# Router logits: high and low weight parts packed into one stationary matrix and summed in the turn, plus looser pacing of the expert weight loads

A Trainium2 kernel in raw Bass, reviewed for correctness before it was run.

## The reference

~~~python
import numpy as np
import jax
import jax.numpy as jnp
def _softmax(x, axis=-1):
    return jax.nn.softmax(x, axis=axis)
def _gelu(x):
    return jax.nn.gelu(x, approximate=True)
def _silu(x):
    return jax.nn.silu(x)
def _sigmoid(x):
    return jax.nn.sigmoid(x)
def _layernorm(x, axis=-1, eps=1e-05):
    m = jnp.mean(x, axis=axis, keepdims=True)
    v = jnp.var(x, axis=axis, keepdims=True)
    return (x - m) / jnp.sqrt(v + eps)
def _scatter_add(tgt, idx, src, axis=0):
    return tgt.at[idx].add(src)
def _segment_sum(src, seg, n):
    return jax.ops.segment_sum(src, seg, n)
kernel_name = 'mk_macaron_d1_jaxref_r8_9a9d88'
def setup_inputs(seed: int=0):
    np.random.seed(seed)
    _w = jnp.asarray
    def _L0_attn_setup():
        import jax, jax.numpy as jnp
        import numpy as np
        B, T, C = (2, 256, 256)
        NH, NKV, HD = (16, 8, 32)
        SOFTCAP = 50.0
        ROPE_BASE = 10000.0
        def _rotate_half(x):
            x1, x2 = (x[..., :x.shape[-1] // 2], x[..., x.shape[-1] // 2:])
            return jnp.concatenate((-x2, x1), axis=-1)
        def _rope_cos_sin(t, head_dim, dtype):
            inv_freq = 1.0 / ROPE_BASE ** (jnp.arange(0, head_dim, 2, dtype=jnp.int32).astype(jnp.float32) / head_dim)
            pos = jnp.arange(t, dtype=jnp.float32)
            freqs = pos[:, None] * inv_freq[None, :]
            emb = jnp.concatenate((freqs, freqs), axis=-1)
            return (jnp.cos(emb).astype(dtype)[None, None], jnp.sin(emb).astype(dtype)[None, None])
        key = jax.random.key(seed)
        ks = jax.random.split(key, 5)
        s = 0.02
        return {'X': jax.random.normal(ks[0], (B, T, C), dtype=jnp.float32), 'Wq': jax.random.normal(ks[1], (C, NH * HD), dtype=jnp.float32) * s, 'Wk': jax.random.normal(ks[2], (C, NKV * HD), dtype=jnp.float32) * s, 'Wv': jax.random.normal(ks[3], (C, NKV * HD), dtype=jnp.float32) * s, 'Wo': jax.random.normal(ks[4], (NH * HD, C), dtype=jnp.float32) * s}
    _L0_attn_in = _L0_attn_setup()
    def _L0_ffn_setup():
        import jax, jax.numpy as jnp
        import numpy as np
        B, S, H = (2, 256, 256)
        E, K, F = (32, 4, 176)
        FS = 704
        EPS = 1e-06
        CAP = 128
        key = jax.random.key(seed)
        ks = jax.random.split(key, 10)
        s = 0.02
        return {'hidden_states': jax.random.normal(ks[0], (B, S, H), jnp.float32), 'w_norm': 1.0 + 0.02 * jax.random.normal(ks[1], (H,), jnp.float32), 'w_router': s * jax.random.normal(ks[2], (H, E), jnp.float32), 'w_gate': s * jax.random.normal(ks[3], (E, H, F), jnp.float32), 'w_up': s * jax.random.normal(ks[4], (E, H, F), jnp.float32), 'w_down': s * jax.random.normal(ks[5], (E, F, H), jnp.float32), 'sw_gate': s * jax.random.normal(ks[6], (H, FS), jnp.float32), 'sw_up': s * jax.random.normal(ks[7], (H, FS), jnp.float32), 'sw_down': s * jax.random.normal(ks[8], (FS, H), jnp.float32), 'w_shared_gate': s * jax.random.normal(ks[9], (H, 1), jnp.float32)}
    _L0_ffn_in = _L0_ffn_setup()
    _d = {'L0_attn_X': _L0_attn_in['X'], 'L0_attn_Wq': _L0_attn_in['Wq'], 'L0_attn_Wk': _L0_attn_in['Wk'], 'L0_attn_Wv': _L0_attn_in['Wv'], 'L0_attn_Wo': _L0_attn_in['Wo'], 'L0_ffn_w_norm': _L0_ffn_in['w_norm'], 'L0_ffn_w_router': _L0_ffn_in['w_router'], 'L0_ffn_w_gate': _L0_ffn_in['w_gate'], 'L0_ffn_w_up': _L0_ffn_in['w_up'], 'L0_ffn_w_down': _L0_ffn_in['w_down'], 'L0_ffn_sw_gate': _L0_ffn_in['sw_gate'], 'L0_ffn_sw_up': _L0_ffn_in['sw_up'], 'L0_ffn_sw_down': _L0_ffn_in['sw_down'], 'L0_ffn_w_shared_gate': _L0_ffn_in['w_shared_gate']}
    _x0 = _d['L0_attn_X']
    _d['L0_attn_X'] = jax.random.normal(jax.random.fold_in(jax.random.key(seed), 1), (16, 256, 256), dtype=_x0.dtype)
    del _x0
    return _d
def reference(L0_attn_X, L0_attn_Wq, L0_attn_Wk, L0_attn_Wv, L0_attn_Wo, L0_ffn_w_norm, L0_ffn_w_router, L0_ffn_w_gate, L0_ffn_w_up, L0_ffn_w_down, L0_ffn_sw_gate, L0_ffn_sw_up, L0_ffn_sw_down, L0_ffn_w_shared_gate):
    def _L0_attn_ref(X, Wq, Wk, Wv, Wo):
        import jax, jax.numpy as jnp
        import numpy as np
        B, T, C = (2, 256, 256)
        NH, NKV, HD = (16, 8, 32)
        SOFTCAP = 50.0
        ROPE_BASE = 10000.0
        def _rotate_half(x):
            x1, x2 = (x[..., :x.shape[-1] // 2], x[..., x.shape[-1] // 2:])
            return jnp.concatenate((-x2, x1), axis=-1)
        def _rope_cos_sin(t, head_dim, dtype):
            inv_freq = 1.0 / ROPE_BASE ** (jnp.arange(0, head_dim, 2, dtype=jnp.int32).astype(jnp.float32) / head_dim)
            pos = jnp.arange(t, dtype=jnp.float32)
            freqs = pos[:, None] * inv_freq[None, :]
            emb = jnp.concatenate((freqs, freqs), axis=-1)
            return (jnp.cos(emb).astype(dtype)[None, None], jnp.sin(emb).astype(dtype)[None, None])
        b, t, c = X.shape
        n_rep = NH // NKV
        q = (X @ Wq).reshape(b, t, NH, HD).transpose(0, 2, 1, 3)
        k = (X @ Wk).reshape(b, t, NKV, HD).transpose(0, 2, 1, 3)
        v = (X @ Wv).reshape(b, t, NKV, HD).transpose(0, 2, 1, 3)
        cos, sin = _rope_cos_sin(t, HD, X.dtype)
        q = q * cos + _rotate_half(q) * sin
        k = k * cos + _rotate_half(k) * sin
        k = jnp.repeat(k, n_rep, axis=1)
        v = jnp.repeat(v, n_rep, axis=1)
        scale = 256.0 ** (-0.5)
        att = jnp.einsum('bhqd,bhkd->bhqk', q, k) * scale
        att = SOFTCAP * jnp.tanh(att / SOFTCAP)
        causal = jnp.tril(jnp.ones((t, t), dtype=bool))
        att = jnp.where(causal[None, None], att, -jnp.inf)
        att = jax.nn.softmax(att, axis=-1)
        y = jnp.einsum('bhqk,bhkd->bhqd', att, v)
        y = y.transpose(0, 2, 1, 3).reshape(b, t, NH * HD)
        return y @ Wo
    def _L0_ffn_ref(hidden_states, w_norm, w_router, w_gate, w_up, w_down, sw_gate, sw_up, sw_down, w_shared_gate):
        import jax, jax.numpy as jnp
        import numpy as np
        B, S, H = (2, 256, 256)
        E, K, F = (32, 4, 176)
        FS = 704
        EPS = 1e-06
        CAP = 128
        inp = hidden_states
        xf = inp.astype(jnp.float32)
        var = jnp.mean(xf * xf, axis=-1, keepdims=True)
        x = (w_norm * (xf * jax.lax.rsqrt(var + EPS))).astype(inp.dtype)
        Bq, Sq, Hq = x.shape
        x = x.reshape(-1, Hq)
        T = Bq * Sq
        logits = x @ w_router
        probs = jax.nn.softmax(logits.astype(jnp.float32), axis=-1)
        w_topk, sel = jax.lax.top_k(probs, K)
        w_topk = w_topk.astype(x.dtype)
        flat_e = sel.reshape(-1)
        order = jnp.argsort(flat_e)
        sorted_e = flat_e[order]
        counts = jnp.zeros((E,), jnp.int32).at[flat_e].add(1)
        starts = jnp.cumsum(counts) - counts
        pos = jnp.arange(T * K) - starts[sorted_e]
        tok = order // K
        valid = pos < CAP
        dest = jnp.where(valid, pos, CAP)
        buf = jnp.zeros((E, CAP + 1, Hq), x.dtype).at[sorted_e, dest].set(x[tok])
        buf = buf[:, :CAP]
        g = jnp.einsum('ech,ehf->ecf', buf, w_gate)
        u = jnp.einsum('ech,ehf->ecf', buf, w_up)
        y = jnp.einsum('ecf,efh->ech', jax.nn.silu(g) * u, w_down)
        wv = w_topk.reshape(-1)[order] * valid.astype(x.dtype)
        gath = y[sorted_e, jnp.minimum(pos, CAP - 1)]
        out = jnp.zeros((T, Hq), x.dtype).at[tok].add(gath * wv[:, None])
        sh = jax.nn.silu(x @ sw_gate) * (x @ sw_up) @ sw_down
        sh = jax.nn.sigmoid(x @ w_shared_gate) * sh
        out = out + sh
        return inp + out.reshape(Bq, Sq, Hq)
    x = L0_attn_X
    x = x + 0.5 * _L0_ffn_ref(_layernorm(x, axis=-1), L0_ffn_w_norm, L0_ffn_w_router, L0_ffn_w_gate, L0_ffn_w_up, L0_ffn_w_down, L0_ffn_sw_gate, L0_ffn_sw_up, L0_ffn_sw_down, L0_ffn_w_shared_gate)
    x = x + _L0_attn_ref(_layernorm(x, axis=-1), L0_attn_Wq, L0_attn_Wk, L0_attn_Wv, L0_attn_Wo)
    x = x + 0.5 * _L0_ffn_ref(_layernorm(x, axis=-1), L0_ffn_w_norm, L0_ffn_w_router, L0_ffn_w_gate, L0_ffn_w_up, L0_ffn_w_down, L0_ffn_sw_gate, L0_ffn_sw_up, L0_ffn_sw_down, L0_ffn_w_shared_gate)
    return x
_drawn_inputs = setup_inputs
def setup_inputs(seed=0):
    import zlib
    import numpy as np
    out = dict(_drawn_inputs(seed))
    spreads = {}
    factors = {'L0_attn_Wq': 8.0,
     'L0_attn_Wk': 8.0,
     'L0_attn_Wv': 3.769,
     'L0_attn_Wo': 3.772,
     'L0_ffn_w_norm': 8.0,
     'L0_ffn_w_router': 8.0,
     'L0_ffn_w_gate': 8.0,
     'L0_ffn_w_up': 8.0,
     'L0_ffn_w_down': 8.0,
     'L0_ffn_sw_gate': 6.956,
     'L0_ffn_sw_up': 6.87,
     'L0_ffn_sw_down': 6.856,
     'L0_ffn_w_shared_gate': 8.0}
    for name, (base, spread) in spreads.items():
        noise = np.random.default_rng([zlib.crc32(name.encode()), seed]).standard_normal(out[name].shape)
        drawn = base * np.exp(spread * noise) if base else spread * noise
        out[name] = jnp.asarray(drawn.astype(out[name].dtype))
    for name, factor in factors.items():
        out[name] = (out[name] * factor).astype(out[name].dtype)
    return out
~~~

## The kernel before

This version passed the check below.

Parts that the change does not touch are left out, as marked.

~~~python
from contextlib import ExitStack
import numpy as np
import concourse.bass as bass
from concourse import mybir
P = 128
F32 = mybir.dt.float32
F32R = mybir.dt.float32r
BF16 = mybir.dt.bfloat16
I32 = mybir.dt.int32
U32 = mybir.dt.uint32
ALU = mybir.AluOpType
ACT = mybir.ActivationFunctionType
AX = mybir.AxisListType
SEQS, SEQ, C = 16, 256, 256
T = SEQS * SEQ
KC = C // P
HEADS, KV_HEADS, HD = 16, 8, 32
REP = HEADS // KV_HEADS
E, TOPK, FE = 32, 4, 176
FS = 704
CAP = 128
LN_EPS, RMS_EPS = 1e-5, 1e-6
BLK = 512
NB = T // BLK
TJ = BLK // P
MT = 6
LAST = FS - 5 * P
GU = 2 * MT - 1
RW = E + 2
PAD = P
UNDERFLOW = -104.0
SOFTCAP = 50.0
QK_SCALE = 256.0 ** -0.5
FD = FE // 2
HELD_W = 4
HELD_D = 3
HELD_ROWS = 6
HELD_Y = 4
HELD_X = 4
ZW = C + E
HELD_F = 3
STORES = (2,) * (HELD_X - 1) + (TJ, 1)
LAST_ORDER = (2, 3, 0, 1)
TILES = T // P
WARM = 36
# ... lines 46 to 55 left out
def wait_apart(engine, sem, value, marks):
    engine.wait_ge(sem, value)
    engine.sem_inc(marks, 1)
def split_matmul(nc, out, w_hi, w_lo, x_hi, x_lo, first, last):
    nc.tensor.matmul(out, w_hi, x_hi, start=first, stop=False)
    nc.tensor.matmul(out, w_lo, x_hi, start=False, stop=False)
    return nc.tensor.matmul(out, w_hi, x_lo, start=False, stop=last)
class SharedWeights:
# ... lines 64 to 91 left out
    def load_down(self, sp):
        sp.dma_start(self.down[:, 0:MT - 1, :], self.ins["sw_down"][0:(MT - 1) * P, :].rearrange("(c p) n -> p c n", p=P)
                     ).then_inc(self.down_loaded, 16)
        for at in (slice(0, LAST), slice(LAST, P)):
            sp.dma_start(self.down[at, MT - 1, :], self.ins["sw_down"][(MT - 1) * P:FS, :]).then_inc(self.down_loaded, 16)
    def gate_up_split(self, engine):
        engine.wait_ge(self.lo_made, self.gu_total)
    def high_gate_up(self, act, first, behind):
        for n in range(first, behind):
            hi, lo, raw = self.gu_splits[n]
            if n < 2:
                act.wait_ge((self.gate_loaded, self.up_loaded)[n], 16)
            act.copy(hi, raw).then_inc(self.hi_made, 1)
    def high_down(self, pool):
        pool.wait_ge(self.down_loaded, 48)
        pool.tensor_copy(self.m.down_hi[:], self.down[:]).then_inc(self.down_hi_made, 1)
    def low_gate_up(self, dve, first, behind):
        for n in range(first, behind):
            hi, lo, raw = self.gu_splits[n]
            dve.wait_ge(self.hi_made, n + 1)
            dve.tensor_tensor(lo, raw, hi.bitcast(F32), ALU.subtract).then_inc(self.lo_made, 1)
    def low_down(self, dve):
        dve.wait_ge(self.down_hi_made, 1)
        for hi, lo, raw in self.down_splits:
            dve.tensor_tensor(lo, raw, hi.bitcast(F32), ALU.subtract).then_inc(self.lo_made, 1)
        dve.tensor_copy(self.m.down_lo[LAST:P, MT - 1, :], self.m.zeros[LAST:P, 0:C]).then_inc(self.lo_made, 1)
class AttentionWeights:
# ... lines 119 to 152 left out
    def high_part(self, act, n):
        if n == 0:
            act.wait_ge(self.loaded, 16 * self.n_loads)
        hi, lo, raw = self.splits[n]
        act.copy(hi, raw).then_inc(self.hi_made, 1)
    def low_part(self, dve, n):
        hi, lo, raw = self.splits[n]
        dve.wait_ge(self.hi_made, n + 1)
        dve.tensor_tensor(lo, raw, hi.bitcast(F32), ALU.subtract)
class Front:
# ... lines 163 to 189 left out
    def load_first(self, sp, begun):
        for half, signal in enumerate((begun, self.x_loaded[0])):
            at = slice(2 * half, 2 * half + 2)
            sp.dma_start(self.blocks[0][:, at], self.src[0:BLK, :].rearrange("(j p) c -> p j c", p=P)[:, at]
                         ).then_inc(signal, 16)
    def step(self, dve, ins, apart=False):
        ins.then_inc(self.stat, 1)
        self.steps += 1
# ... lines 198 to 209 left out
    def variances(self, dve, b, ins):
# ... lines 211 to 218 left out
        self.step(dve, dve.tensor_tensor(var_in[:, q, 1, :], var_in[:, q, 1, :], var, ALU.mult))
        dve.tensor_scalar(var_in[:, q, 1, :], var_in[:, q, 1, :], RMS_EPS, None, ALU.add).then_inc(self.vars_ready, 1)
    def scales(self, pool, b):
        q = b % HELD_F
# ... lines 223 to 231 left out
        pool.tensor_tensor(self.base_shift[:, q], self.back[:, q], self.half[:, q], ALU.mult)
        pool.tensor_scalar(self.base_scale[:, q], self.half[:, q], 1.0, None, ALU.add).then_inc(self.base_scales_ready, 1)
def setup(nc, m, ins, front, weights, scratch, sem):
    raw_router = scratch[:, 0, 0:KC * P].rearrange("p (k n) -> p k n", k=KC)
# ... lines 236 to 247 left out
    def on_sync(sp):
        front.load_first(sp, begun)
        sp.wait_ge(made, 1)
        sp.dma_start(raw_router[:, :, 0:E], ins["w_router"].rearrange("(k p) n -> p k n", p=P)).then_inc(loaded, 16)
        sp.dma_start(raw_router[:, :, E:E + 1], ins["w_sgate"].rearrange("(k p) n -> p k n", p=P),
                     allow_slow_non_contiguous=True).then_inc(loaded, 16)
        for k in range(KC):
            sp.dma_start(m.w_norm[:, k:k + 1], ins["w_norm"][k * P:(k + 1) * P].rearrange("(p a) -> p a", a=1),
                         allow_slow_non_contiguous=True).then_inc(loaded, 16)
        sp.dma_start(m.w_norm_pairs[:], ins["w_norm"].rearrange("(p k) -> p k", k=KC)).then_inc(loaded, 16)
        front.load(sp, 1)
# ... lines 259 to 264 left out
    def on_gpsimd(pool):
        pool.memset(raw_router, 0.0).then_inc(made, 1)
        pool.memset(zeros[:], 0.0).then_inc(made, 1)
        pool.iota(iota_i, [[1, E]], base=0, channel_multiplier=0).then_inc(made, 1)
        pool.iota(slot_i, [[1, P]], base=0, channel_multiplier=0).then_inc(made, 1)
        pool.iota(part_i, [[0, 1]], base=0, channel_multiplier=1).then_inc(made, 1)
        pool.memset(m.ident[:], 0.0).then_inc(made, 1)
        pool.memset(m.upto[:], 1.0).then_inc(made, 1)
        pool.memset(m.earlier[:], 0.0).then_inc(made, 1)
        pool.memset(m.neg_half[:], -0.5).then_inc(made, 1)
        pool.memset(m.ones_f[:], 1.0).then_inc(made, 1)
        pool.wait_ge(made, 10)
        for g in range(4):
            at = slice(g * TILES, (g + 1) * TILES)
            pool.memset(m.earlier[at, at], 1.0).then_inc(made, 1)
        pool.wait_ge(made, 14)
        pool.affine_select(out=m.ident[:], in_=m.ident[:], compare_op=ALU.not_equal, fill=1.0, base=0,
                           pattern=[[-1, P]], channel_multiplier=1).then_inc(constants, 1)
        pool.affine_select(out=m.upto[:], in_=m.upto[:], compare_op=ALU.is_ge, fill=0.0, base=0,
                           pattern=[[1, P]], channel_multiplier=-1).then_inc(constants, 1)
        pool.affine_select(out=m.earlier[:], in_=m.earlier[:], compare_op=ALU.is_gt, fill=0.0, base=0,
                           pattern=[[1, P]], channel_multiplier=-1).then_inc(constants, 1)
        front.scales(pool, 0)
    def on_scalar(act):
        act.wait_ge(loaded, (3 + KC) * 16)
        act.copy(m.router_hi[:], raw_router).then_inc(hi_made, 1)
    def on_vector(dve):
        dve.wait_ge(made, 5)
        dve.tensor_copy(m.iota_e[:], iota_i)
        dve.tensor_copy(m.slot_f[:], slot_i)
        dve.tensor_copy(m.part_f[:], part_i)
        dve.tensor_scalar(m.pad_f[:], part_i, T + 1.0, None, ALU.add)
        dve.tensor_scalar(tile_i, part_i, TILES - 1, None, ALU.bitwise_and).then_inc(tile_made, 1)
        dve.wait_ge(tile_made, 1)
        dve.tensor_scalar(m.tile_f[:], tile_i, 1.0, None, ALU.add)
        dve.wait_ge(begun, 16)
        for j in range(TJ):
            if j == TJ // 2:
                dve.wait_ge(front.x_loaded[0], 16)
            last = dve.bn_stats(front.stats[:, j, :], front.blocks[0][:, j, :])
        front.variances(dve, 0, last)
        dve.wait_ge(hi_made, 1)
        dve.tensor_tensor(m.router_lo[:], raw_router, m.router_hi[:].bitcast(F32), ALU.subtract).then_inc(router_made, 1)
    def on_tensor(pe, spare):
        pe.wait_ge(constants, 1)
        for n in range(WARM):
            nc.tensor.transpose(spare, m.ident[:], m.ident[:])
        pe.wait_ge(constants, 3)
    def router_split(pe):
        pe.wait_ge(router_made, 1)
    def rows_cleared(pool):
        pool.wait_ge(cleared, 3 * 16)
    begin = Stage([])
    begin.on_sync, begin.on_gpsimd, begin.on_tensor = on_sync, on_gpsimd, on_tensor
    begin.on_scalar, begin.on_vector = on_scalar, on_vector
    begin.router_split, begin.rows_cleared = router_split, rows_cleared
    return begin
def ffn(nc, m, tag, acc, front, ins, attention_next=False):
    ctx = ExitStack()
    with ctx:
        def sb(name, shape, dt, scope=ctx):
            return scope.enter_context(nc.sbuf_tensor(f"{name}_{tag}", shape, dt))
        def psum(name, shape):
            return ctx.enter_context(nc.psum_tensor(f"{name}_{tag}", shape, F32))
        signals = []
        begun = {}
        def sem(name, total=0):
            if name not in m.shared:
                m.shared[name] = (nc.alloc_semaphore(name=name), total)
# ... lines 334 to 343 left out
        ROUTES = ((0, 1, 2), (2, 3, 4), (4, 5, 6), (6, 7, None))
        MERGED = 4
        LEAD = 16
        EARLY = 3
        HALVES, THIRDS = 2, 3
        PIECES = GU * HALVES + TJ * THIRDS
        LAST_PIECE = (NB - MERGED) * PIECES
        COMBINED = NB - 1
        SPLITS_FROM = LEAD + 5 * E // 2
        COMBINE_AT = [LAST_PIECE - 12, LAST_PIECE - 9, LAST_PIECE - 7]
# ... lines 354 to 468 left out
        combined = sem("combined", COMBINED - MERGED)
        w_gu_loaded = [sem(f"w_gu_loaded{n}", 32 * (E // HELD_W)) for n in range(HELD_W)]
        w_down_loaded = [sem(f"w_down_loaded{n}", 16 * len(range(n, E, HELD_D))) for n in range(HELD_D)]
        w_down_hi_made = sem("w_down_hi_made", E)
        w_down_lo_made = sem("w_down_lo_made", E)
        gathered = [sem(f"gathered{n}", 16 * len(range(n, E, HELD_ROWS))) for n in range(HELD_ROWS)]
        xT_ready = sem("xT_ready", E)
        xT_copied = sem("xT_copied", E)
        gu_done = sem("gu_done", E)
        silu_done = sem("silu_done", E)
        prod_done = sem("prod_done", E)
        prodT_ready = sem("prodT_ready", E)
        prodT_hi_ready = sem("prodT_hi_ready", E)
        prodT_lo_ready = sem("prodT_lo_ready", E)
        y_ready = sem("y_ready", E)
        y_scaled = sem("y_scaled", E)
        added = sem("added", 16 * E)
        weights_due = sem("weights_due", E - HELD_W)
        def block_rows(dram, b):
            return dram[b * BLK:(b + 1) * BLK, :].rearrange("(j p) c -> p j c", p=P)
        def held(b):
            return {MERGED - 1: HELD_X, NB - 1: HELD_X - 1}.get(b, b % HELD_X)
        def down_bank(b, j):
            if b < NB - 1:
                return down[j // 2][:, j % 2, :]
            return (down[0][:, 0, :], down[1][:, 0, :], gu[2][:, 0:C], small[:, 0:C])[j]
        def gu_bank(b, c):
            return gu[c % 3] if b < MERGED else gu[c % 2]
        def listed(r):
            bank = gu[2] if r == 1 else small
            return bank[:].rearrange("p (n t) -> p n t", t=P)
        def piece_of(p):
            return MERGED + p // PIECES, p % PIECES
# ... lines 502 to 505 left out
        def product_at(i):
            if i == GU * HALVES - 1:
                return MT - 1
            return (i - 3) // 4 if i < GU * HALVES and i % 4 == 3 else None
        pe, act, dve = nc.tensor, nc.scalar, nc.vector
        def turn(r):
            at_least(pe, lT_taken, r)
            for j in range(TJ):
                reached(pe, z_ready, TJ * r + j + 1)
                for k in range(KC):
                    last = nc.tensor.transpose(zT[k][:, j * P:(j + 1) * P], z[:, r % 2, j, k * P:(k + 1) * P], m.ident[:])
                    if j == TJ - 1:
                        last.then_inc(zT_ready, 1)
        def first_router():
            for k in range(KC):
                reached(pe, hi_ready, k + 1)
                nc.tensor.matmul(down[0][:].rearrange("p j c -> p (j c)"), m.router_hi[:, k, :], x_hi[0][:, k, :],
                                 start=k == 0, stop=False)
                nc.tensor.matmul(down[0][:].rearrange("p j c -> p (j c)"), m.router_lo[:, k, :], x_hi[0][:, k, :],
                                 start=False, stop=False)
            for k in range(KC):
                reached(pe, lo_ready, k + 1)
                last = nc.tensor.matmul(down[0][:].rearrange("p j c -> p (j c)"), m.router_hi[:, k, :], x_lo[0][:, k, :],
                                        start=False, stop=k == KC - 1)
            last.then_inc(lT_ready, 1)
        def router(r):
            h = held(r)
            for k in range(KC):
                reached(pe, lo_ready, KC * r + k + 1)
                last = split_matmul(nc, zT[0][:], m.router_hi[:, k, :], m.router_lo[:, k, :], x_hi[h][:, k, :],
                                    x_lo[h][:, k, :], k == 0, k == KC - 1)
            last.then_inc(lT_ready, 1)
        def make_z(r, pieces=range(TJ)):
            q, h = r % 2, r % HELD_F
            reached(act, front.scales_ready, r + 1)
            at_least(act, zT_ready, KC * (r - 1))
            at_least(act, z_stored[q], 16 * (r // 2))
            for j in pieces:
                nc.scalar.activation(z[:, q, j, :], front.blocks[h][:, j, :], ACT.Identity,
                                     bias=front.z_shift[:, h, j:j + 1],
                                     scale=front.z_scale[:, h, j:j + 1]).then_inc(z_ready, 1)
        def x_hi_parts(r):
            h = held(r)
            if MERGED <= r < NB - 1:
                reached(act, gu_ready, GU * (r - MERGED + 1))
            for k in range(KC):
                reached(act, zT_ready, r * KC + k + 1)
                nc.scalar.activation(x_hi[h][:, k, :], zT[k][:], ACT.Copy, scale=m.w_norm[:, k:k + 1]).then_inc(hi_ready, 1)
        def x_lo_parts(r):
            for k in range(KC):
                reached(dve, hi_ready, r * KC + k + 1)
                dve.scalar_tensor_tensor(out=x_lo[held(r)][:, k, :], in0=zT[k][:], scalar=m.w_norm[:, k:k + 1],
                                         in1=x_hi[held(r)][:, k, :].bitcast(F32), op0=ALU.mult,
                                         op1=ALU.subtract).then_inc(lo_ready, 1)
        def input_split(pe):
            reached(pe, lo_ready, KC)
        def on_sync(sp, before, following):
# ... lines 563 to 598 left out
            def load_gate_up(e):
                for half, name in enumerate(("w_gate", "w_up")):
                    sp.dma_start(w_gu[:, e % HELD_W, half, :, :], ins[name][e].rearrange("(p k) f -> p k f", k=KC)
                                 ).then_inc(w_gu_loaded[e % HELD_W], 16)
            def load_down(e):
                at_least(sp, w_down_lo_made, e - HELD_D + 1)
# ... lines 605 to 636 left out
            for b in range(MERGED):
                slot(b, *ROUTES[b])
                if b == 0 and attention_weights:
                    attention_weights.load_projections(sp, weights)
            store_base(NB - 1)
            reached(sp, out_stored[HELD_X], 16)
            for q in range(2):
                reached(sp, z_stored[q], 16 * (NB // 2))
                reached(sp, probs_stored[q], 16 * (NB // 2))
            load_down(0)
            load_down(1)
            reached(sp, gathered[1], 16)
            load_down(2)
            load_gate_up(EARLY)
            for e in range(HELD_W, E):
                reached(sp, weights_due, e - HELD_W + 1)
                load_down(e - 1)
                reached(sp, gu_done, e - HELD_W + 1)
                load_gate_up(e)
            load_down(E - 1)
            if attention_weights:
                for n in range(4):
                    reached(sp, gu_done, E - 3 + n)
                    attention_weights.load_output(sp, n)
            reached(sp, added, 16 * E)
            if following:
                for b in range(2):
                    following.load_norm(sp, b)
            for b in range(MERGED, NB):
                reload(b)
            if following:
# ... lines 668 to 677 left out
        def on_gpsimd(pool, before, following):
            def make_base(r):
# ... lines 680 to 683 left out
                for j in range(TJ):
                    pool.tensor_scalar(base[held(r)][:, j, :], front.blocks[q][:, j, :], front.base_scale[:, q, j:j + 1],
                                       front.base_shift[:, q, j:j + 1], ALU.mult, ALU.add).then_inc(base_ready, 1)
            def gather(e):
                n = e % HELD_ROWS
                reached(pool, lists_ready, e // 4 + 1)
                at_least(pool, y_scaled, e - HELD_ROWS + 1)
                pool.indirect_dma_start(
                    out=gathered_rows[:, n, :], out_offset=None, in_=m.z_rows,
                    in_offset=bass.IndirectOffsetOnAxis(ap=slots[:, e:e + 1], axis=0),
                    bounds_check=last_row, oob_is_err=False).then_inc(gathered[n], 16)
            def add(e):
                at_least(pool, added, 16 * e)
                reached(pool, y_scaled, e + 1)
                pool.indirect_dma_start(
                    out=acc, out_offset=bass.IndirectOffsetOnAxis(ap=slots[:, e:e + 1], axis=0),
                    in_=y[:, e % HELD_Y, :], in_offset=None, compute_op=ALU.add,
                    bounds_check=last_row, oob_is_err=True).then_inc(added, 16)
            last_row = pool.to_reg(T + PAD - 1)
            if begin:
# ... lines 704 to 721 left out
                front.scales(pool, r)
            for r in range(NB - 2, NB):
                make_base(r)
            for q in range(2):
                reached(pool, z_stored[q], 16 * (NB // 2))
                reached(pool, probs_stored[q], 16 * (NB // 2))
            if begin:
                begin.rows_cleared(pool)
            for e in range(HELD_ROWS):
                gather(e)
            for b in range(MERGED):
                reached(pool, out_stored[held(b)], 16)
            reached(pool, base_stored, 16 * (NB - MERGED))
            for e in range(E):
                add(e)
                if e + HELD_W < E:
                    pool.memset(tick[:, e:e + 1], 0.0).then_inc(weights_due, 1)
                if e + HELD_ROWS < E:
                    gather(e + HELD_ROWS)
        def on_tensor(pe, before, following):
            def turn_logits(r):
                reached(pe, lT_taken, r + 1)
                at_least(pe, counted, r)
                for j in range(TJ):
                    last = nc.tensor.transpose(logits[:, j, :], logitsT[0:RW, j * P:(j + 1) * P], m.ident[0:RW, 0:RW])
                last.then_inc(logits_ready, 1)
            def count(r):
                reached(pe, chosen_ready, r + 1)
                for k in range(TOPK):
                    last = nc.tensor.matmul(upto[:], chosen[:, k * TJ:(k + 1) * TJ, :].rearrange("p j e -> p (j e)"),
                                            m.upto[:], start=k == 0, stop=k == TOPK - 1)
                last.then_inc(pos_ready, 1)
            def tile_starts():
                reached(pe, counted, NB)
                reached(pe, rank_loaded, 16 * 4)
                nc.tensor.matmul(starts, m.earlier[:], rank[:, :, P - 1], start=True, stop=True).then_inc(starts_ready, 1)
            def find(r):
                reached(pe, in_tile_ready, 1)
                at_least(pe, lists_ready, r if r > 2 else r - 1)
                for n in range(4):
                    g, e = divmod(r * 4 + n, E8)
                    at = slice(g * TILES, (g + 1) * TILES)
                    last = nc.tensor.matmul(listed(r)[:, n, :], in_tile[at, e, :], rank[at, e, :], start=True, stop=True)
                last.then_inc(listed_ready, 1)
            def gate_up(b, c, k):
# ... lines 767 to 939 left out
                if e < E - 8 and e % 4 == 0:
                    find(2 + e // 4)
                for p in third_piece:
                    piece(p)
            for p in range(behind_experts, LAST_PIECE):
                piece(p)
                if p == behind_experts:
                    down_expert(E - 1)
                if following:
                    following.tensor_beside(pe, LAST_PIECE - p)
        def on_scalar(act, before, following):
            def take_logits(r):
                reached(act, lT_ready, r + 1)
                at_least(act, logits_ready, r)
                bank = zT[0][:] if before or r > 0 else down[0][:].rearrange("p j c -> p (j c)")
                nc.scalar.copy(logitsT[0:RW, :], bank[0:RW, :]).then_inc(lT_taken, 1)
            def exponentials(r):
                reached(act, top_ready, r + 1)
                at_least(act, probs_ready, r)
                nc.scalar.activation(exps[:], d[:], ACT.Exp).then_inc(exps_ready, 1)
                nc.scalar.activation(exp_gate[:], gate_in[:], ACT.Exp, scale=-1.0).then_inc(exps_ready, 1)
                at_least(act, warmed, r)
                nc.scalar.activation(warm[:], m.w_norm[:, 0:1], ACT.Silu).then_inc(warmed, 1)
            def silu_of(b, mt):
                reached(act, gu_ready, b * GU + 2 * mt + 1)
                at_least(act, prod_ready, b * MT + mt - 1)
                bank = gu_bank(b, 2 * mt)
                if mt < MT - 1:
                    nc.scalar.activation(silu[:, mt % 2, :], bank[:], ACT.Silu).then_inc(silu_ready, 1)
                else:
                    nc.scalar.activation(silu[LAST:P, mt % 2, :], bank[0:LAST, :], ACT.Silu).then_inc(silu_ready, 1)
            def a_hi_part(b, mt):
                reached(act, prod_ready, b * MT + mt + 1)
                at_least(act, down_ready, 2 * b)
                rows_ = slice(0, P if mt < MT - 1 else LAST)
                nc.scalar.copy(a_hi[rows_, mt, :], act_gu[rows_, mt % 2, :]).then_inc(a_hi_ready, 1)
            def first_slot(f, r, s):
                silu_of(0, 0)
# ... lines 978 to 1077 left out
            def high_products(e):
                reached(act, prodT_ready, e + 1)
                at_least(act, y_ready, e)
                nc.scalar.copy(prodT_hi[:], prodT_ps).then_inc(prodT_hi_ready, 1)
            def high_down(e):
                reached(act, w_down_loaded[e % HELD_D], 16 * (e // HELD_D + 1))
                at_least(act, y_ready, e - 1)
                nc.scalar.copy(w_down_hi[:, e % 2], w_down[:, e % HELD_D]).then_inc(w_down_hi_made, 1)
            def scale(e):
                if e == 0:
# ... lines 1088 to 1132 left out
        def on_vector(dve, before, following):
            def step(ins_, apart=False):
                front.step(dve, ins_, apart)
            def statistics(r):
# ... lines 1137 to 1197 left out
            def list_tokens(r):
# ... lines 1199 to 1204 left out
                dve.scalar_tensor_tensor(out=slots[:, r * 4:(r + 1) * 4], in0=token[:, s], scalar=-float(P),
                                         in1=local[:, s], op0=ALU.add, op1=ALU.add).then_inc(lists_ready, 1)
            def list_experts(r):
                list_places(r)
# ... lines 1209 to 1220 left out
            def a_lo_part(b, mt):
                reached(dve, a_hi_ready, b * MT + mt + 1)
                if mt < MT - 1:
                    dve.tensor_tensor(a_lo[:, mt, :], act_gu[:, mt % 2, :], a_hi[:, mt, :].bitcast(F32),
                                      ALU.subtract).then_inc(a_lo_ready, 1)
                else:
                    dve.tensor_tensor(a_hi[LAST:P, mt, :], act_gu[0:LAST, mt % 2, :], a_hi[0:LAST, mt, :].bitcast(F32),
                                      ALU.subtract).then_inc(a_lo_ready, 1)
            def outputs(b, half):
                h = held(b)
# ... lines 1231 to 1238 left out
                for j in (2 * half, 2 * half + 1):
                    if b == NB - 1:
                        reached(dve, down_ready, 2 * b + LAST_ORDER.index(j) + 1)
                    if b < MERGED or b == NB - 1:
                        under = base[h] if b < MERGED else back[b - MERGED]
                        dve.scalar_tensor_tensor(out=base[h][:, j, :], in0=down_bank(b, j), scalar=half_gate[:, b, j:j + 1],
                                                 in1=under[:, j, :], op0=ALU.mult, op1=ALU.add).then_inc(out_ready, 1)
                    else:
                        dve.tensor_scalar(base[h][:, j, :], down_bank(b, j), half_gate[:, b, j:j + 1], None,
                                          ALU.mult).then_inc(out_ready, 1)
            def combine(b):
                reached(dve, reloaded[b - MERGED], 16)
                dve.tensor_tensor(base[held(b)], base[held(b)], back[b - MERGED], ALU.add).then_inc(combined, 1)
            def first_slot(f, r, s):
                top_experts(f)
# ... lines 1254 to 1403 left out
            def low_products(e):
                reached(dve, prodT_hi_ready, e + 1)
                dve.tensor_tensor(prodT_lo[:], prodT_ps, prodT_hi[:].bitcast(F32), ALU.subtract).then_inc(prodT_lo_ready, 1)
            def low_down(e):
                reached(dve, w_down_hi_made, e + 1)
# ... lines 1409 to 1463 left out
def attention(nc, m, src, dst, before):
    ctx = ExitStack()
    with ctx:
        def sb(name, shape, dt):
            return ctx.enter_context(nc.sbuf_tensor(f"{name}_at", shape, dt))
        def psum(name, shape):
            return ctx.enter_context(nc.psum_tensor(f"{name}_at", shape, F32))
        signals = []
        def sem(name):
            signals.append(nc.alloc_semaphore(name=f"{name}_at"))
            return signals[-1]
        QT = SEQ // P
        GROUPS = 2
        UNITS = GROUPS * QT
        PIECES = 3
        JH = 4
        PIECE_BANK = (1, 0, 0, 1)
        W = REP * SEQ
        HELD = 6
# ... lines 1483 to 1499 left out
        BLOCKS = W // HD
# ... lines 1501 to 1629 left out
        def output(b):
# ... lines 1631 to 1642 left out
            last.then_inc(out_ready, 1)
        def tensor_slot(b, q, behind=True, ahead=True, further=True, following=None):
            score_unit(b, q, 0)
            if behind:
# ... lines 1647 to 1693 left out
        def aT_hi_part(b):
            act.wait_ge(aT_ready, b + 1)
            at_least(act, piece_ready, 4 * b)
            nc.scalar.copy(aT_hi[:], pj[0][:]).then_inc(aT_hi_ready, 1)
        def copy_v(b, q):
            act.wait_ge(piece_ready, 4 * b + 4)
            at_least(act, pv_done, UNITS * (b - 1))
            nc.scalar.copy(v[:, q], pj[PIECE_BANK[3]][:]).then_inc(v_copied, 1)
        def cap(b, u):
            act.wait_ge(scores_ready, b * UNITS + u + 1)
# ... lines 1704 to 1707 left out
        def exponential(b, u):
# ... lines 1709 to 1711 left out
            nc.scalar.activation(probs[:, u, :, 0:n], capped[:, u % 2, :, 0:n], ACT.Exp,
                                 scale=SOFTCAP).then_inc(exp_ready, 1)
        def take_values(b, g, engine=act, copy=nc.scalar.copy):
            engine.wait_ge(pv_done, b * UNITS + QT * (g + 1))
            if isinstance(b, int) and b == 0 and g == 0:
                engine.wait_ge(ffn_stored, 1)
            at_least(engine, y_ready, b * GROUPS + (g - 1))
            copy(pv_sb[:, g, :], pv[:]).then_inc(taken, 1)
        def y_hi_part(b, g, engine=act, copy=nc.scalar.copy):
            engine.wait_ge(y_ready, b * GROUPS + g + 1)
            at_least(engine, out_ready, b)
            copy(y_hi[:, g, :], y[:, g, :]).then_inc(y_hi_ready, 1)
        def scalar_slot(b, q, held, behind=True, ahead=True, further=True, following=None):
            cap(b, 0)
            exponential(b, 0)
# ... lines 1727 to 1764 left out
        def rope_sum(b, q, n):
            c = 2 * ((n - 1) % PIECES)
            pool.wait_ge(sin_done, b * PIECES + n + 1)
            pool.tensor_tensor(roped[:, q, c:c + 2, :], by_cos[:, n], by_sin[:, n], ALU.add).then_inc(roped_ready, 1)
        def causal(b, u):
            wait_apart(pool, exp_ready, b * UNITS + u + 1, pool_marks)
            n = REP * (SEQ - u % QT * P)
            diag = probs[:, u, :, 0:n].rearrange("p j (r s) -> p j r s", r=REP)[:, :, :, 0:P]
            pool.affine_select(out=diag, in_=diag, compare_op=ALU.is_ge, fill=m.zero_reg, base=0,
                               pattern=[[0, JH], [0, REP], [1, P]], channel_multiplier=-1).then_inc(probs_ready, 1)
        def gpsimd_slot(b, q, further=True, following=None):
            if further:
                root(b + 2)
# ... lines 1778 to 1805 left out
        def statistics(b):
# ... lines 1807 to 1816 left out
            dve.wait_ge(stat, b * 2 + 2)
            dve.tensor_scalar(var_in[:], moments[:, :, 1], LN_EPS, None, ALU.add).then_inc(var_ready, 1)
        def aT_lo_part(b):
            dve.wait_ge(aT_hi_ready, b + 1)
            dve.tensor_tensor(aT_lo[:], pj[0][:], aT_hi[:].bitcast(F32), ALU.subtract).then_inc(aT_lo_ready, 1)
        def turn(b, n):
            dve.wait_ge(piece_ready, b * 4 + n + 1)
# ... lines 1824 to 1826 left out
            dve.tensor_tensor(by_cos[:, n], bank[:], cos, ALU.mult)
            dve.stream_shuffle(turned[:, n], bank[:], [(i + HD // 2) % HD for i in range(HD)]).then_inc(turned_ready, 1)
        def add_tiles(b, g):
            dve.wait_ge(probs_ready, b * UNITS + QT * (g + 1))
# ... lines 1831 to 1834 left out
            second = probs[:, QT * g + 1, :, 0:REP * P].rearrange("p j (r s) -> p j r s", r=REP)
            dve.tensor_tensor(both[:, g], first, second, ALU.add).then_inc(summed, 1)
        def invert(b, g):
            n = b * GROUPS + g
# ... lines 1839 to 1852 left out
        def residual(b):
            dve.wait_ge(out_ready, b + 1)
            dve.tensor_tensor(xn[:, b % HELD], xn[:, b % HELD], pj[0][:], ALU.add).then_inc(x2_ready, 1)
        def vector_slot(b, following=None):
            behind, further = b > 0, b + 2 < SEQS
# ... lines 1858 to 1866 left out
            if not behind:
                dve.wait_ge(o_hi_ready, 1)
                dve.tensor_tensor(o_lo[:], m.o[:], o_hi[:].bitcast(F32), ALU.subtract).then_inc(o_lo_ready, 1)
                add_tiles(b, 0)
            turn(b + 1, 2)
# ... lines 1872 to 2036 left out
        stage.scalar_take_values, stage.scalar_high_part = scalar_take_values, scalar_high_part
        stage.vector_last_low_part, stage.vector_last_residual = vector_last_low_part, vector_last_residual
        stage.on_sync, stage.on_gpsimd, stage.on_tensor = on_sync, on_gpsimd, on_tensor
        stage.on_scalar, stage.on_vector = on_scalar, on_vector
        return stage
def build(nc, ins, out):
    m = Memory()
    ctx = ExitStack()
    with ctx:
        def sb(name, shape, dt):
            return ctx.enter_context(nc.sbuf_tensor(name, shape, dt))
        m.gu_hi = sb("gu_hi", [P, KC, GU, P], F32R)
        m.gu_lo = sb("gu_lo", [P, KC, GU, P], F32R)
        m.down_hi = sb("down_hi", [P, MT, C], F32R)
        m.down_lo = sb("down_lo", [P, MT, C], F32R)
        m.router_hi = sb("router_hi", [P, KC, P], F32R)
        m.router_lo = sb("router_lo", [P, KC, P], F32R)
        m.qk_hi = sb("qk_hi", [P, KC, 6, P], F32R)
        m.qk_lo = sb("qk_lo", [P, KC, 6, P], F32R)
        m.v_hi = sb("v_hi", [P, KC, C], F32R)
        m.v_lo = sb("v_lo", [P, KC, C], F32R)
        m.o = sb("o", [P, 4, C], F32)
        m.w_norm = sb("w_norm", [P, KC], F32)
        m.w_norm_pairs = sb("w_norm_pairs", [P, KC], F32)
        m.zeros = sb("zeros", [P, ZW], F32)
        m.cos = sb("cos", [P, SEQ], F32)
        m.sin = sb("sin", [P, SEQ], F32)
        m.ident = sb("ident", [P, P], F32)
        m.upto = sb("upto", [P, P], BF16)
        m.earlier = sb("earlier", [P, P], BF16)
        m.slot_f = sb("slot_f", [P, P], F32)
        m.part_f = sb("part_f", [P, 1], F32)
# ... lines 2069 to 2073 left out
        m.z_rows = nc.dram_tensor("z_rows", [T + PAD, ZW], F32, kind="Internal").ap()
        m.counts = nc.dram_tensor("counts", [TILES, E, P], BF16, kind="Internal").ap()
        m.acc1 = nc.dram_tensor("acc1", [T + PAD, C], F32, kind="Internal").ap()
        m.x2 = nc.dram_tensor("x2", [T, C], F32, kind="Internal").ap()
# ... lines 2078 to 2102 left out
        def tools(stack, signals, tag):
            def sem(name):
                signals.append(nc.alloc_semaphore(name=f"{name}_{tag}"))
                return signals[-1]
            return lambda name, shape, dt: stack.enter_context(nc.sbuf_tensor(f"{name}_{tag}", shape, dt)), sem
# ... lines 2108 to 2119 left out
NAMES = {"X": "L0_attn_X", "Wq": "L0_attn_Wq", "Wk": "L0_attn_Wk", "Wv": "L0_attn_Wv", "Wo": "L0_attn_Wo",
# ... lines 2121 to 2123 left out
def rotary_tables():
    inv_freq = (np.float32(1.0) / np.float32(10000.0) ** (np.arange(0, HD, 2, dtype=np.float32) / np.float32(HD)))
    freqs = np.arange(SEQ, dtype=np.float32)[:, None] * inv_freq.astype(np.float32)[None, :]
    angle = np.tile(np.concatenate((freqs, freqs), axis=-1).T, (P // HD, 1))
    sign = np.tile(np.repeat(np.array([-1.0, 1.0], np.float32), HD // 2), P // HD)[:, None]
    return np.cos(angle).astype(np.float32), (np.sin(angle) * sign).astype(np.float32)
def kernel(**inputs):
# ... lines 2131 to 2136 left out
    ins = {name: nc.dram_tensor(f"in_{name}", a.shape, mybir.dt.from_np(a.dtype), kind="ExternalInput").ap()
           for name, a in arrays.items()}
    out = nc.dram_tensor("out", [T + PAD, C], F32, kind="ExternalOutput").ap()
# ... lines 2140 to 2143 left out
~~~

## The change

The router's high and low weight parts need only 34 of the 128 stationary columns each, so both go side by side into one `m.router` tile. Each block then needs two matmuls per `k` instead of three. The two partial logits come out on rows 0–33 and 34–67 and are added while being turned, by a matmul against a stacked pair of identities, `m.both_parts`. Separately, the expert weight loads may run one expert further ahead of the accumulating adds: the first paced load waits for no tick, and each later one needs one tick fewer.

~~~diff
--- before.py
+++ after.py
@@ -26,8 +26,9 @@
 MT = 6
 LAST = FS - 5 * P
 GU = 2 * MT - 1
 RW = E + 2
+RW2 = 2 * RW
 PAD = P
 UNDERFLOW = -104.0
 SOFTCAP = 50.0
 QK_SCALE = 256.0 ** -0.5
@@ -286,9 +287,9 @@
                            pattern=[[1, P]], channel_multiplier=-1).then_inc(constants, 1)
         front.scales(pool, 0)
     def on_scalar(act):
         act.wait_ge(loaded, (3 + KC) * 16)
-        act.copy(m.router_hi[:], raw_router).then_inc(hi_made, 1)
+        act.copy(m.router[:], raw_router).then_inc(hi_made, 1)
     def on_vector(dve):
         dve.wait_ge(made, 5)
         dve.tensor_copy(m.iota_e[:], iota_i)
         dve.tensor_copy(m.slot_f[:], slot_i)
@@ -302,17 +303,21 @@
             if j == TJ // 2:
                 dve.wait_ge(front.x_loaded[0], 16)
             last = dve.bn_stats(front.stats[:, j, :], front.blocks[0][:, j, :])
         front.variances(dve, 0, last)
+        dve.wait_ge(constants, 1)
+        dve.tensor_tensor(m.both_parts[0:RW2, :], m.ident[0:RW2, 0:RW], m.ident[0:RW2, RW:RW2], ALU.add
+                          ).then_inc(router_made, 1)
         dve.wait_ge(hi_made, 1)
-        dve.tensor_tensor(m.router_lo[:], raw_router, m.router_hi[:].bitcast(F32), ALU.subtract).then_inc(router_made, 1)
+        dve.tensor_tensor(m.router[:, :, RW:RW2], raw_router[:, :, 0:RW], m.router[:, :, 0:RW].bitcast(F32),
+                          ALU.subtract).then_inc(router_made, 1)
     def on_tensor(pe, spare):
         pe.wait_ge(constants, 1)
         for n in range(WARM):
             nc.tensor.transpose(spare, m.ident[:], m.ident[:])
         pe.wait_ge(constants, 3)
     def router_split(pe):
-        pe.wait_ge(router_made, 1)
+        pe.wait_ge(router_made, 2)
     def rows_cleared(pool):
         pool.wait_ge(cleared, 3 * 16)
     begin = Stage([])
     begin.on_sync, begin.on_gpsimd, begin.on_tensor = on_sync, on_gpsimd, on_tensor
@@ -482,9 +487,9 @@
         prodT_lo_ready = sem("prodT_lo_ready", E)
         y_ready = sem("y_ready", E)
         y_scaled = sem("y_scaled", E)
         added = sem("added", 16 * E)
-        weights_due = sem("weights_due", E - HELD_W)
+        weights_due = sem("weights_due", E - HELD_W - 1)
         def block_rows(dram, b):
             return dram[b * BLK:(b + 1) * BLK, :].rearrange("(j p) c -> p j c", p=P)
         def held(b):
             return {MERGED - 1: HELD_X, NB - 1: HELD_X - 1}.get(b, b % HELD_X)
@@ -518,23 +523,21 @@
                         last.then_inc(zT_ready, 1)
         def first_router():
             for k in range(KC):
                 reached(pe, hi_ready, k + 1)
-                nc.tensor.matmul(down[0][:].rearrange("p j c -> p (j c)"), m.router_hi[:, k, :], x_hi[0][:, k, :],
+                nc.tensor.matmul(down[0][:].rearrange("p j c -> p (j c)"), m.router[:, k, :], x_hi[0][:, k, :],
                                  start=k == 0, stop=False)
-                nc.tensor.matmul(down[0][:].rearrange("p j c -> p (j c)"), m.router_lo[:, k, :], x_hi[0][:, k, :],
-                                 start=False, stop=False)
             for k in range(KC):
                 reached(pe, lo_ready, k + 1)
-                last = nc.tensor.matmul(down[0][:].rearrange("p j c -> p (j c)"), m.router_hi[:, k, :], x_lo[0][:, k, :],
+                last = nc.tensor.matmul(down[0][:].rearrange("p j c -> p (j c)"), m.router[:, k, :], x_lo[0][:, k, :],
                                         start=False, stop=k == KC - 1)
             last.then_inc(lT_ready, 1)
         def router(r):
             h = held(r)
             for k in range(KC):
                 reached(pe, lo_ready, KC * r + k + 1)
-                last = split_matmul(nc, zT[0][:], m.router_hi[:, k, :], m.router_lo[:, k, :], x_hi[h][:, k, :],
-                                    x_lo[h][:, k, :], k == 0, k == KC - 1)
+                nc.tensor.matmul(zT[0][:], m.router[:, k, :], x_hi[h][:, k, :], start=k == 0, stop=False)
+                last = nc.tensor.matmul(zT[0][:], m.router[:, k, :], x_lo[h][:, k, :], start=False, stop=k == KC - 1)
             last.then_inc(lT_ready, 1)
         def make_z(r, pieces=range(TJ)):
             q, h = r % 2, r % HELD_F
             reached(act, front.scales_ready, r + 1)
@@ -648,9 +651,9 @@
             reached(sp, gathered[1], 16)
             load_down(2)
             load_gate_up(EARLY)
             for e in range(HELD_W, E):
-                reached(sp, weights_due, e - HELD_W + 1)
+                at_least(sp, weights_due, e - HELD_W)
                 load_down(e - 1)
                 reached(sp, gu_done, e - HELD_W + 1)
                 load_gate_up(e)
             load_down(E - 1)
@@ -733,18 +736,19 @@
                 reached(pool, out_stored[held(b)], 16)
             reached(pool, base_stored, 16 * (NB - MERGED))
             for e in range(E):
                 add(e)
-                if e + HELD_W < E:
+                if e + HELD_W + 1 < E:
                     pool.memset(tick[:, e:e + 1], 0.0).then_inc(weights_due, 1)
                 if e + HELD_ROWS < E:
                     gather(e + HELD_ROWS)
         def on_tensor(pe, before, following):
             def turn_logits(r):
                 reached(pe, lT_taken, r + 1)
                 at_least(pe, counted, r)
                 for j in range(TJ):
-                    last = nc.tensor.transpose(logits[:, j, :], logitsT[0:RW, j * P:(j + 1) * P], m.ident[0:RW, 0:RW])
+                    last = nc.tensor.matmul(logits[:, j, :], logitsT[0:RW2, j * P:(j + 1) * P], m.both_parts[0:RW2, :],
+                                            start=True, stop=True)
                 last.then_inc(logits_ready, 1)
             def count(r):
                 reached(pe, chosen_ready, r + 1)
                 for k in range(TOPK):
@@ -951,9 +955,9 @@
             def take_logits(r):
                 reached(act, lT_ready, r + 1)
                 at_least(act, logits_ready, r)
                 bank = zT[0][:] if before or r > 0 else down[0][:].rearrange("p j c -> p (j c)")
-                nc.scalar.copy(logitsT[0:RW, :], bank[0:RW, :]).then_inc(lT_taken, 1)
+                nc.scalar.copy(logitsT[0:RW2, :], bank[0:RW2, :]).then_inc(lT_taken, 1)
             def exponentials(r):
                 reached(act, top_ready, r + 1)
                 at_least(act, probs_ready, r)
                 nc.scalar.activation(exps[:], d[:], ACT.Exp).then_inc(exps_ready, 1)
@@ -2048,10 +2052,10 @@
         m.gu_hi = sb("gu_hi", [P, KC, GU, P], F32R)
         m.gu_lo = sb("gu_lo", [P, KC, GU, P], F32R)
         m.down_hi = sb("down_hi", [P, MT, C], F32R)
         m.down_lo = sb("down_lo", [P, MT, C], F32R)
-        m.router_hi = sb("router_hi", [P, KC, P], F32R)
-        m.router_lo = sb("router_lo", [P, KC, P], F32R)
+        m.router = sb("router", [P, KC, P], F32R)
+        m.both_parts = sb("both_parts", [P, RW], F32)
         m.qk_hi = sb("qk_hi", [P, KC, 6, P], F32R)
         m.qk_lo = sb("qk_lo", [P, KC, 6, P], F32R)
         m.v_hi = sb("v_hi", [P, KC, C], F32R)
         m.v_lo = sb("v_lo", [P, KC, C], F32R)
~~~

## The check

The check is the build for the chip, then a run in the instruction-level simulator with its race detector on. The run must end, and the outputs must be finite and agree with the reference within bounds. The ways it can end:

A. it passes
B. a data race: two accesses to the same memory (SBUF, PSUM or DRAM) that nothing orders, a PSUM bank conflict among them
C. a semaphore race: a wait that different increments can meet, or an increment or clear that is not ordered with a wait and can change what the wait sees
D. deadlock or hang: instructions wait on each other for ever, whether the build finds the cycle, the simulator stops, or the run times out
E. NaN or inf turns up in an output or on the way
F. wrong values: finite, but they differ from the reference by more than the check allows
G. a read of memory that was never written or still holds another tile's data, or an access out of bounds
H. the build refuses the kernel: no space, an operand or instruction that the hardware rules do not allow, or a check of the builder such as low-precision accumulation
I. the chip stops the program with an error

## The review, before the run

**`m.router` contents and order.** ACT writes all 128 columns with `act.copy(m.router[:], raw_router).then_inc(hi_made, 1)`. DVE then overwrites columns 34–67 after `dve.wait_ge(hi_made, 1)`, so the write after write is ordered. DVE reads columns 0–33 and writes 34–67, which do not overlap. Columns 68–127 are rounded zeros from `pool.memset(raw_router, 0.0)`, so nothing is unwritten. Both writers produce F32R, as before.

**`m.both_parts`.** For p < 34 the first slice puts a one at column p. For 34 ≤ p < 68 the second puts a one at column p − 34. The product is therefore row j plus row j + 34, the wanted sum. DVE reads `m.ident` after `dve.wait_ge(constants, 1)`, and the first `constants` increment belongs to ident's `affine_select`. PE already uses the same wait. Pool reaches that instruction without needing DVE, since `front.scales(pool, 0)` comes later, so there is no cycle. Both inputs start at partition 0.

**`router_made`.** DVE raises it twice, in order, and PE waits for 2. That covers both new tiles before `first_router` and `turn_logits`. The old `first_router` already needed `router_lo`, so `router_split` must come before it. The second ffn uses the same PE queue, after that wait. The last reader of `raw_router` still signals last, so reuse of the scratch behind PE stays ordered.

**Router matmuls.** `m.router` against `x_hi`, then `x_lo`, gives hi·x on rows 0–33 and lo·x on rows 34–67. The extra lo·x_lo term only helps accuracy. `start` is set at the first write and `stop` at the last, in both `first_router` and `router`. Each remains one group over one 512-column bank, and the waits on `hi_ready` and `lo_ready` are unchanged.

**`take_logits` and `turn_logits`.** ACT copies 68 rows, all written by the matmul. Reuse of `logitsT` is held by `at_least(act, logits_ready, r)`, and PE waits for `lT_taken`. The matmul has K = 68, M = 128, N = 34, so its output shape equals the old transpose's. Operands are F32: the old transpose used the F32 identity. Each of the four `j` writes is a complete start/stop group on its own columns. Clearing the bank's written bits loses no partial sum, because `count` issues its four matmuls together.

**Least trusted place.** The allocation of `logitsT` is not shown. It must have at least 68 partitions, with rows 34–67 not lent to anything else. The old code sliced `logitsT[0:RW, ...]` everywhere, which would be pointless on a 34-row tensor, so a full 128-row tile is likely. A leftover use of `router_hi` or `router_lo` in hidden lines would stop the build, but every visible use is replaced.

**`weights_due`.** Pool now ticks when `e + 5 < 32`, so e = 0..26, which is 27 increments. SP asks for `e - HELD_W`, from 0 at e = 4 to 27 at e = 31. The declared total is 27, so the second ffn's offset agrees. `at_least` is already called with zero and negative values, so 0 must mean no wait. Each request is one lower than before and each tick still comes after the same add, so no new cycle arises.

**Weight buffers.** Reuse does not rest on the ticks. `load_gate_up(e)` follows `reached(sp, gu_done, e - HELD_W + 1)`. `load_down(e)` follows `w_down_lo_made` at `e - HELD_D + 1`. These also keep two generations off one DMA semaphore. All slots have been loaded once before this loop, but the earlier tenants are guarded by the waits on `w_down_lo_made` and `gu_done`, not by the removed first wait.

**Space.** Two 1024-byte rows per partition become 1024 + 136 bytes.

**Numerics.** hi and lo sums are rounded separately and added in fp32, about the same error as the old single accumulation. A changed top-4 choice would need a near tie.

A 0.87, B 0.02, C 0.01, D 0.01, E 0.01, F 0.03, G 0.02, H 0.03, I 0.00

Forecast: A.

## The result

The version passed the check. It also gave the right result on a Trainium2 chip.

## Why

**`m.router` is written by two engines in a fixed order.** ACT fills all 128 columns with `act.copy(m.router[:], raw_router).then_inc(hi_made, 1)`. DVE passes `dve.wait_ge(hi_made, 1)` before it overwrites columns 34 to 67. DVE reads columns 0 to 33 in that instruction, so input and output do not overlap. Columns 68 to 127 carry the zeros of `pool.memset(raw_router, 0.0)`. The low part written before the ACT copy would have been overwritten by zeros (not run).

**PE waits for both new tiles.** DVE raises `router_made` once after `m.both_parts` and once after the low columns, and the wait became `pe.wait_ge(router_made, 2)`. The first increment comes before `dve.wait_ge(hi_made, 1)`. A wait left at 1 could therefore have let PE read `m.router` while DVE still wrote its low columns (not run).

**The stacked identity sums the right rows.** RW is 34 and RW2 is 68. Row p below 34 has its one at column p, and row p from 34 to 67 has it at column p − 34. The turn therefore yields row j plus row j + 34. DVE reads `m.ident` after `dve.wait_ge(constants, 1)`, and the first `constants` increment is the one on the `affine_select` of `m.ident`. Only rows 0 to 67 of `m.both_parts` are written, and `m.both_parts[0:RW2, :]` reads only those.

**The PSUM groups stay whole.** `router` starts at `k == 0` with `x_hi` and stops at the last `k` with `x_lo`, all on `zT[0][:]`. `first_router` does the same on `down[0]`. The stationary operand still has 128 columns, so the matmuls write the same partitions as before. ACT now reads 68 rows of the bank, but after `lT_ready`. Before `turn` writes `zT` again, it has `at_least(pe, lT_taken, r)`.

In `turn_logits` each `j` is a complete group with `start=True, stop=True`. By the Trainium skill's page on PSUM, a starting matmul clears the written bits of its whole bank in the quadrants it writes, and leaves the data. The earlier `j` results therefore stay readable, and none of them is added to later. One group spread over several `j` calls with partial sums would have been at risk; the printed code shows none there.

**The tick counts agree.** Pool ticks when `e + HELD_W + 1 < E`, so for e from 0 to 26: 27 increments. SP asks for `e - HELD_W`, from 0 at e = 4 to 27 at e = 31. The declared total is `E - HELD_W - 1`, also 27. A total left at 28 would, if it sets the second call's offset, have made SP wait for a tick that never comes (not run).

**The weight slots do not rest on the ticks.** `load_gate_up(e)` still follows `reached(sp, gu_done, e - HELD_W + 1)`. `load_down(e)` still has `at_least(sp, w_down_lo_made, e - HELD_D + 1)`. The ticks only pace the loads, so one tick fewer frees no slot early.

**What is not settled.** The allocation of `logitsT` and the bodies of `reached`, `at_least` and `sem` are left out. The pass shows that they fit, not how. The turn used to be a transpose and is now an fp32 matmul that adds. The pass shows the logits stay accurate enough for these inputs, and gives no margin to a changed top-4 choice.

## On a chip

A simulator pass leaves open whether the chip's fp32 matmul rounds the summed logits closely enough to keep the same top-4 choices. PSUM bank conflicts are among the things the check's race detector already looks for. The reported chip run gave the right result, which answers this for that run only. The rounding point rests on nothing shown beyond that run.

## The review in hindsight

The forecast of A was right. The steps that decided it were the count "e = 0..26, which is 27 increments" against requests from 0 to 27, and the observation that "Reuse does not rest on the ticks", which makes the looser pacing harmless. The `router_made` count of 2 and the row map of `m.both_parts` were worked out with numbers as well. The weakest visible place, the left-out allocation of `logitsT`, was named as such and given a reason.

One real gap is in the numerics. The review says the hi and lo sums are "rounded separately and added in fp32", and it compares the new matmul's shape and operand type with the old transpose's, but does not ask whether a matmul, which computes on values, is as exact as a transpose, which moves them. The replaced line in `turn_logits` raises that question. The exactness of that product was assumed; the run showed it close enough for these inputs.

## What to carry to other kernels

When two tiles are merged into one that two engines write, check that the whole-tile write comes first, that the partial overwrite waits for it, and that the consumer's wait covers every producer's write. When a loop's signalling bound is loosened, recount the increments, the largest wait and any declared total together, then find the separate waits that guard the buffers. When a transpose becomes a matmul that sums, check the row map of the constant operand and that no group in the same PSUM bank is left half accumulated.
